# A change to a kernel

A Trainium2 kernel in raw Bass for eight cores. Each change is traced through the code before it is run; then its result is given, and at the end why.

## The inputs

From the reference program:

~~~python
kernel_name = 'mk_seq_postln_d1_jaxref_1024_821260'
def setup_inputs(seed: int = 0):
    np.random.seed(seed)
    _w = jnp.asarray
    def _L0_attn_setup():
        import jax, jax.numpy as jnp
        import numpy as np
        from math import sqrt
        DIM, RANK, NHEADS = (1024, 64, 16)
        B, T = (2, 2048)
        key = jax.random.key(seed)
        kx, kq, kk, kv = jax.random.split(key, 4)
        QK_a = sqrt(6.0 / (RANK + DIM))
        VO_a = sqrt(6.0 / (NHEADS * DIM + DIM))
        x = jax.random.normal(kx, (B, T, DIM), dtype=jnp.float32)
        Q = jax.random.uniform(kq, (NHEADS, RANK, DIM), jnp.float32, -QK_a, QK_a)
        K = jax.random.uniform(kk, (NHEADS, RANK, DIM), jnp.float32, -QK_a, QK_a)
        VO = jax.random.uniform(kv, (NHEADS, DIM, DIM), jnp.float32, -VO_a, VO_a)
        return {'x': x, 'Q': Q, 'K': K, 'VO': VO}
    _L0_attn_in = _L0_attn_setup()
    def _L0_ffn_setup():
        import jax, jax.numpy as jnp
        import numpy as np
        D_MODEL, D_FF, RANK = (1024, 4096, 256)
        B, S = (4, 4096)
        key = jax.random.key(seed)
        ks = jax.random.split(key, 7)
        return {'x': jax.random.normal(ks[0], (B, S, D_MODEL), dtype=jnp.float32), 'U1': jax.random.normal(ks[1], (D_MODEL, RANK), dtype=jnp.float32) * 0.02, 'V1': jax.random.normal(ks[2], (RANK, D_FF), dtype=jnp.float32) * 0.02, 'b1': jnp.zeros((D_FF,), dtype=jnp.float32), 'U2': jax.random.normal(ks[3], (D_FF, RANK), dtype=jnp.float32) * 0.02, 'V2': jax.random.normal(ks[4], (RANK, D_MODEL), dtype=jnp.float32) * 0.02, 'b2': jnp.zeros((D_MODEL,), dtype=jnp.float32)}
    _L0_ffn_in = _L0_ffn_setup()
    _d = {
        "L0_attn_x": _L0_attn_in["x"],
        "L0_attn_Q": _L0_attn_in["Q"],
        "L0_attn_K": _L0_attn_in["K"],
        "L0_attn_VO": _L0_attn_in["VO"],
        "L0_ffn_U1": _L0_ffn_in["U1"],
        "L0_ffn_V1": _L0_ffn_in["V1"],
        "L0_ffn_b1": _L0_ffn_in["b1"],
        "L0_ffn_U2": _L0_ffn_in["U2"],
        "L0_ffn_V2": _L0_ffn_in["V2"],
        "L0_ffn_b2": _L0_ffn_in["b2"],
    }
    _x0 = _d["L0_attn_x"]
    _d["L0_attn_x"] = jax.random.normal(jax.random.fold_in(jax.random.key(seed), 1), (4, 4096, 1024), dtype=_x0.dtype)
    del _x0
    return _d
~~~

## The kernel

This version passes the check below. Parts that the changes do not touch are left out, as marked.

~~~python
import contextlib
import numpy as np
import concourse.bass as bass
import concourse.mybir as mybir
from concourse.bass_utils import run_bass_kernel_spmd
F32 = mybir.dt.float32
BF = mybir.dt.bfloat16
ACT = mybir.ActivationFunctionType
ALU = mybir.AluOpType
D = 1024
T = 4096
TQ = 2048
NH = 16
R = 64
NB = 4
TB = 512
NTT = TB // 128
NUC = T // 128
NDC = D // 128
DFF = 4096
RK = 256
NFT = DFF // 128
EPS = 1e-5
QK_SCALE = 1.0 / 32.0
NM = NB * NH
NQ = 8 * NM
LEAD = 11
NST = 16
def build_nc():
    nc = bass.Bass("TRN2", target_bir_lowering=False)
    x = nc.dram_tensor("x", [T, D], F32, kind="ExternalInput").ap()
    q_in = nc.dram_tensor("q", [NH, R, D], F32, kind="ExternalInput").ap()
    k_in = nc.dram_tensor("k", [NH, R, D], F32, kind="ExternalInput").ap()
    vo_in = nc.dram_tensor("vo", [NH, D, D], F32, kind="ExternalInput").ap()
    u1_in = nc.dram_tensor("u1", [D, RK], F32, kind="ExternalInput").ap()
    v1_in = nc.dram_tensor("v1", [RK, DFF], F32, kind="ExternalInput").ap()
    b1_in = nc.dram_tensor("b1", [DFF], F32, kind="ExternalInput").ap()
    u2_in = nc.dram_tensor("u2", [DFF, RK], F32, kind="ExternalInput").ap()
    v2_in = nc.dram_tensor("v2", [RK, D], F32, kind="ExternalInput").ap()
    b2_in = nc.dram_tensor("b2", [D], F32, kind="ExternalInput").ap()
    xk_d = nc.dram_tensor("xk_d", [NH // 2, 2, 128, T // 2], BF, kind="Internal").ap()
    xq_d = nc.dram_tensor("xq_d", [NH // 2, 128, TQ], BF, kind="Internal").ap()
    h1_d = nc.dram_tensor("h1_d", [TQ, D], F32, kind="Internal").ap()
    hb_d = nc.dram_tensor("hb_d", [TQ, D], BF, kind="Internal").ap()
    y = nc.dram_tensor("y", [TQ, D], F32, kind="ExternalOutput").ap()
    sem = nc.alloc_semaphore
    with contextlib.ExitStack() as stA:
        x_tok = stA.enter_context(nc.sbuf_tensor("x_tok", [128, NUC * D], BF))
# ... lines 49 to 58 left out
        with contextlib.ExitStack() as stS:
            sb = lambda name, shape, dt: stS.enter_context(nc.sbuf_tensor(name, shape, dt))
# ... lines 61 to 66 left out
            pst = [stS.enter_context(nc.psum_tensor(f"pst{i}", [128, 1024], BF))
                   for i in range(2)]
            pp = [stS.enter_context(nc.psum_tensor(f"pp{i}", [128, 512], F32))
                  for i in range(4)]
            def tile_no(kind, i):
                if kind == "k":
                    return i
                if kind == "q":
                    return 12 + i
                return 8 + i if i < 4 else 16 + i
            def proj_no(kind, i, pr):
                n = 2 * i + (1 if kind == "q" else 0) if i < 4 else 4 + i
                return 8 * n + pr
# ... lines 80 to 95 left out
                def transpose_tile(n, src, col):
                    if n >= 2:
                        e.wait_ge(s_tpe, n - 1)
                    for dc in range(NDC):
                        tp = e.transpose(pst[n % 2].ap()[:, dc * 128:(dc + 1) * 128],
                                         src.ap()[:, col + dc * 128:col + (dc + 1) * 128],
                                         idn[:, :])
                        if dc == NDC - 1:
                            tp.then_inc(s_tp, 1)
                def x_tiles(i):
                    e.wait_ge(s_xld[i], 16)
                    for j in range(4):
                        transpose_tile(tile_no("x", 4 * i + j), x_tok, (4 * i + j) * D)
# ... lines 109 to 142 left out
            def scalar_s(e):
                def evict(n, dst, src):
                    e.wait_ge(s_tp, n + 1)
                    e.copy(dst, src).then_inc(s_tpe, 1)
                def x_evict(i):
                    if i >= 2:
                        e.wait_ge(s_pj, proj_no("q" if i - 2 < 4 else "k", i - 2, 7) + 1)
                    for j in range(4):
                        n = tile_no("x", 4 * i + j)
                        evict(n, xT[i % 2].ap().rearrange("p (dc t) -> p dc t", dc=NDC)[
                            :, :, j * 128:(j + 1) * 128],
                            pst[n % 2].ap().rearrange("p (dc t) -> p dc t", dc=NDC))
# ... lines 155 to 163 left out
            def vector_s(e):
                for i in range(8):
                    for kind in (["k", "q"] if i < 4 else ["k"]):
                        dst = xks[i % 2] if kind == "k" else xqs[i % 2]
                        for pr in range(8):
                            n = proj_no(kind, i, pr)
                            e.wait_ge(s_pj, n + 1)
                            if pr == 0 and i >= 2:
                                e.wait_ge((s_xks if kind == "k" else s_xqs)[i % 2],
                                          16 * (i // 2))
                            if kind == "k":
                                e.tensor_scalar_mul(dst.ap()[:, pr * 512:(pr + 1) * 512],
                                                    pp[n % 4].ap()[:, 0:512], QK_SCALE
                                                    ).then_inc(s_pje, 1)
                            else:
                                e.tensor_copy(dst.ap()[:, pr * 512:(pr + 1) * 512],
                                              pp[n % 4].ap()[:, 0:512]).then_inc(s_pje, 1)
# ... lines 181 to 210 left out
        s_Z = sem("s_Z")
        s_rz = sem("s_rz")
        s_tr = [sem("s_tr0"), sem("s_tr1")]
        s_attg = sem("s_attg")
        s_pTe = sem("s_pTe")
        s_vod = [sem("s_vod0"), sem("s_vod1")]
        s_vog = sem("s_vog")
        s_voe = sem("s_voe")
        s_xa = [sem(f"s_xa{tt}") for tt in range(NTT)]
        s_cst = sem("s_cst")
        s_bn1 = sem("s_bn1")
        s_ag1 = sem("s_ag1")
        s_eps1 = sem("s_eps1")
# ... lines 224 to 230 left out
        s_b2 = sem("s_b2")
        s_hT = [sem(f"s_hT{b}") for b in range(NB)]
        s_hrl = [sem("s_hrl0"), sem("s_hrl1")]
        s_hres = sem("s_hres")
# ... lines 235 to 239 left out
        s_q2e = sem("s_q2e")
        s_bn2 = sem("s_bn2")
        s_ag2 = sem("s_ag2")
        s_eps2 = sem("s_eps2")
        s_rs2 = sem("s_rs2")
        s_o = sem("s_o")
        s_y = [sem(f"s_y{b}") for b in range(NB)]
        with contextlib.ExitStack() as stH:
            sb = lambda name, shape, dt: stH.enter_context(nc.sbuf_tensor(name, shape, dt))
            ET = [sb("ET0", [128, NUC * TB], BF), sb("ET1", [128, NUC * TB], BF)]
            Es = [sb("Es0", [128, T], BF), sb("Es1", [128, T], BF)]
            xkh = [sb("xkh0", [128, T // 2], BF), sb("xkh1", [128, T // 2], BF)]
            xqh = [sb("xqh0", [128, TB], BF), sb("xqh1", [128, TB], BF)]
            vo_sb = sb("vo_sb", [128, 2 * NDC * 512], BF)
            pT = [sb("pT0", [128, NDC * TB], BF), sb("pT1", [128, NDC * TB], BF)]
            att = sb("att", [128, NTT * D], F32)
            nm = [sb("nm0", [128, NST], F32), sb("nm1", [128, NST], F32)]
            nM = sb("nM", [128, NST], F32)
            f0 = sb("f0", [128, NST], F32)
            z = [sb("z0", [128, NST], F32), sb("z1", [128, NST], F32)]
            Z = sb("Z", [128, NST], F32)
            rz = sb("rz", [128, NST], F32)
            h1b = sb("h1b", [128, D], BF)
            b1sb = sb("b1sb", [128, NFT], F32)
            bst = sb("bst", [128, 12], F32)
            mv = sb("mv", [128, 8], F32)
            rstd = sb("rstd", [128, 4], F32)
            negh = sb("negh", [128, 1], F32)
            U2sb = [Es[0], Es[1]]
            U1sb, V2sb = xkh[0], xkh[1]
            V1a = ET[0].ap()[:, 3 * 4096:4 * 4096]
            V1b = x_tok.ap()[:, 0:4096]
            hT = [ET[0].ap()[:, b * 4096:(b + 1) * 4096] for b in range(3)]
            hT.append(ET[1].ap()[:, 0:4096])
            h1b3 = ET[1].ap()[:, 4096:8192]
            hres = [x_tok.ap()[:, 4096:4096 + 8192].bitcast(F32),
                    x_tok.ap()[:, 12288:12288 + 8192].bitcast(F32)]
            b2row = x_tok.ap()[:, 20480:20480 + 2048].bitcast(F32)
            NHC = 6
            Hc = [x_tok.ap()[:, 22528 + 512 * i:22528 + 512 * (i + 1)] for i in range(NHC)]
            p1 = [x_tok.ap()[:, 25600 + 1024 * i:25600 + 1024 * (i + 1)] for i in range(2)]
            q2 = [x_tok.ap()[:, 27648 + 1024 * i:27648 + 1024 * (i + 1)] for i in range(2)]
            def res(b, tt):
                if b == 3:
                    return att.ap()[:, tt * D:(tt + 1) * D]
                return hres[b % 2][:, tt * D:(tt + 1) * D]
            def pv_no(kind, b, i):
                if kind == "u1":
                    return (0, 2, 4, 14)[b] + i
                return (6, 16, 24, 32)[b] + i
            ps_sc = stH.enter_context(nc.psum_tensor("ps_sc", [128, 2048], F32))
            pa = [stH.enter_context(nc.psum_tensor(f"pa{i}", [128, 512], F32))
                  for i in range(2)]
            pv = [stH.enter_context(nc.psum_tensor(f"pv{i}", [128, 512], F32))
                  for i in range(2)]
            def st(t, n):
                return t.ap()[:, n % NST:n % NST + 1]
            def es_half(n, half):
                return Es[n % 2].ap().rearrange("p (hf u) -> p hf u", hf=2)[
                    :, :, half * 1024:(half + 1) * 1024]
            sc_view = ps_sc.ap().rearrange("p (hf u) -> p hf u", hf=2)
            def ln1_normalise(e, b, tt):
                k = 4 * b + tt
                e.wait_ge(s_rs1, k + 1)
                a = att.ap()[:, tt * D:(tt + 1) * D]
                e.tensor_scalar(a, a, mv.ap()[:, 2 * tt:2 * tt + 1], rstd.ap()[:, tt:tt + 1],
                                ALU.subtract, ALU.mult).then_inc(s_h1, 1)
                e.wait_ge(s_h1, k + 1)
                if b < NB - 1:
                    if k >= 1:
                        e.wait_ge(s_hbst, 16 * k)
                    e.tensor_copy(h1b.ap()[:, :], a).then_inc(s_h1b, 1)
                else:
                    e.wait_ge(s_attg, 8 * NM)
                    e.tensor_copy(h1b3[:, tt * D:(tt + 1) * D], a).then_inc(s_h1b, 1)
            def tensor_a(e):
                def burst(q):
                    hd, tt, half = q // 8, (q % 8) // 2, q % 2
                    if q % 8 == 0:
                        e.wait_ge(s_hld[hd % 2], 64 * (hd // 2 + 1))
                    if q >= 1:
                        e.wait_ge(s_ex, q)
                    for c in range(2):
                        for hf in range(2):
                            r0 = 64 * hf
                            mm = e.matmul(
                                ps_sc.ap()[:, hf * 1024 + c * 512:hf * 1024 + c * 512 + 512],
                                xqh[hd % 2].ap()[r0:r0 + 64, tt * 128:(tt + 1) * 128],
                                xkh[hd % 2].ap()[r0:r0 + 64,
                                                 half * 1024 + c * 512:
                                                 half * 1024 + c * 512 + 512],
                                start=True, stop=True)
                            if c == 1:
                                mm.then_inc(s_sc, 1)
                def att_group(m, s):
# ... lines 335 to 340 left out
                    for uc in range(NUC):
                        mm = e.matmul(pa[gi % 2].ap()[:, 0:512],
                                      x_tok.ap()[:, uc * D + s * 128:uc * D + (s + 1) * 128],
                                      ET[m % 2].ap()[:, uc * 512:(uc + 1) * 512],
                                      start=(uc == 0), stop=(uc == NUC - 1))
                        if uc == NUC - 1:
                            mm.then_inc(s_attg, 1)
                def vo_group(m, s):
                    vi = 8 * m + s
                    tt, eh = s // 2, s % 2
                    if s == 0:
                        e.wait_ge(s_pTe, 8 * (m + 1))
                    if tt == 0:
                        e.wait_ge(s_vod[eh], 16 * (m + 1))
                    if vi >= 2:
                        e.wait_ge(s_voe, vi - 1)
                    for dc in range(NDC):
                        v0 = (eh * NDC + dc) * 512
                        mm = e.matmul(pv[vi % 2].ap()[:, 0:512],
                                      pT[m % 2].ap()[:, dc * 512 + tt * 128:
                                                     dc * 512 + (tt + 1) * 128],
                                      vo_sb.ap()[:, v0:v0 + 512],
                                      start=(dc == 0), stop=(dc == NDC - 1))
                        if dc == NDC - 1:
                            mm.then_inc(s_vog, 1)
                for q in range(LEAD):
                    burst(q)
                for m in range(NM + 1):
                    for s in range(8):
                        if m < NM:
                            att_group(m, s)
                        if m >= 1:
# ... lines 373 to 377 left out
            def tensor_ffn(e):
                def bank(n):
                    if n >= 2:
                        e.wait_ge(s_pve, n - 1)
                    else:
                        e.wait_ge(s_voe, 8 * NM - 1 + n)
                    return pv[n % 2].ap()[:, 0:512]
                def u1(b, rt):
                    if rt == 0:
                        e.wait_ge(s_hT[b], 64 if b == 3 else 16)
                        e.wait_ge(s_w[0], 16)
                    o = bank(pv_no("u1", b, rt))
                    for dc in range(NDC):
                        mm = e.matmul(o, U1sb.ap()[:, dc * RK + rt * 128:dc * RK + rt * 128 + 128],
                                      hT[b][:, dc * 512:(dc + 1) * 512],
                                      start=(dc == 0), stop=(dc == NDC - 1))
                        if dc == NDC - 1:
                            mm.then_inc(s_pvg, 1)
                def v1(F):
# ... lines 397 to 402 left out
                    if F >= 4:
                        e.wait_ge(s_gl, F - 3)
                    else:
                        e.wait_ge(s_ex, NQ)
                    w = V1a if ft < 16 else V1b
                    for rc in range(2):
                        c = rc * 2048 + (ft % 16) * 128
# ... lines 410 to 414 left out
                def u2(F):
                    b, ft = F // NFT, F % NFT
                    if ft == 0:
                        if b == 0:
                            e.wait_ge(s_w[3], 16)
                            e.wait_ge(s_w[4], 16)
                            e.wait_ge(s_pTe, 8 * NM)
                        else:
                            e.wait_ge(s_q2e, 2 * b)
# ... lines 424 to 429 left out
                def v2(b, i):
                    tt, dh = i // 2, i % 2
                    if i == 0:
                        e.wait_ge(s_q2e, 2 * (b + 1))
                        e.wait_ge(s_w[5], 16)
                    o = bank(pv_no("v2", b, i))
                    for r2 in range(2):
                        mm = e.matmul(o, q2[b % 2][:, r2 * 512 + tt * 128:r2 * 512 + tt * 128 + 128],
                                      V2sb.ap()[:, r2 * D + dh * 512:r2 * D + dh * 512 + 512],
                                      start=(r2 == 0), stop=(r2 == 1))
                        if r2 == 1:
                            mm.then_inc(s_pvg, 1)
# ... lines 442 to 445 left out
                for F in range(NB * NFT):
# ... lines 447 to 450 left out
                    if b < NB - 1 and ft in (4, 6):
                        u1(b + 1, (ft - 4) // 2)
                    if b >= 1 and ft >= 10 and ft % 2 == 0 and ft < 26:
                        v2(b - 1, (ft - 10) // 2)
                for i in range(8):
                    v2(NB - 1, i)
            def scalar_a(e):
                for q in range(NQ):
                    n, half = q // 2, q % 2
                    if half == 0:
                        if n >= 2:
                            e.wait_ge(s_tr[n % 2], 16 * (n // 2))
                        e.wait_ge(s_mx, q + 1)
                        bias = st(nm[0], n)
                    else:
                        e.wait_ge(s_nM, n + 1)
                        e.activation(st(f0, n), st(nm[0], n), ACT.Exp, bias=st(nM, n),
                                     scale=-1.0).then_inc(s_f, 1)
                        bias = st(nM, n)
                    e.activation(es_half(n, half), sc_view, ACT.Exp, bias=bias,
                                 accum_out=st(z[half], n)).then_inc(s_ex, 1)
                    if q >= LEAD:
                        m, s = (q - LEAD) // 8, (q - LEAD) % 8
                        turn = 8 * (m % NH) + s - 3
                        if m >= NH and 0 <= turn < 8:
                            b, tt = m // NH - 1, turn // 2
                            rows = slice(b * 512 + tt * 128, b * 512 + (tt + 1) * 128)
                            if turn % 2 == 0:
# ... lines 479 to 481 left out
                                e.dma_start(hb_d[rows, :], h1b.ap()[:, :]
                                            ).then_inc(s_hbst, 16)
                            else:
                                e.wait_ge(s_h1st, 16 * (4 * b + tt + 1))
                                nxt = slice((b + 1) * 512 + tt * 128, (b + 1) * 512 + (tt + 1) * 128)
                                e.dma_start(att.ap()[:, tt * D:(tt + 1) * D], x[nxt, :]
                                            ).then_inc(s_xa[tt], 16)
                e.wait_ge(s_b1, 16)
                e.wait_ge(s_attg, 8 * NM)
                for F in range(NB * NFT):
                    ft = F % NFT
                    e.wait_ge(s_hm, F + 1)
                    if F >= NHC:
                        e.wait_ge(s_u2, 2 * (F - NHC + 1))
                    e.activation(Hc[F % NHC], ps_sc.ap()[:, (F % 4) * 512:(F % 4) * 512 + 512],
                                 ACT.Gelu_apprx_tanh, bias=b1sb.ap()[:, ft:ft + 1]
                                 ).then_inc(s_gl, 1)
            def vector_a(e):
                def ln1_stats(b, tt, eh):
                    k = 4 * b + tt
                    e.wait_ge(s_voe, 8 * (NH * (b + 1) - 1) + 2 * tt + eh + 1)
                    e.bn_stats(bst.ap()[:, 6 * eh:6 * eh + 6],
                               att.ap()[:, tt * D + eh * 512:tt * D + eh * 512 + 512]
                               ).then_inc(s_bn1, 1)
                    if eh == 1:
                        e.wait_ge(s_bn1, 2 * (k + 1))
                        e.bn_aggr(mv.ap()[:, 2 * tt:2 * tt + 2], bst.ap()[:, 0:12]
                                  ).then_inc(s_ag1, 1)
                def ln1_norm(b, tt):
                    ln1_normalise(e, b, tt)
                def norm(n):
                    e.wait_ge(s_ex, 2 * n + 2)
                    e.scalar_tensor_tensor(st(Z, n), st(z[0], n), st(f0, n), st(z[1], n),
                                           ALU.mult, ALU.add).then_inc(s_Z, 1)
                    e.wait_ge(s_Z, n + 1)
                    e.reciprocal(st(rz, n), st(Z, n)).then_inc(s_rz, 1)
                def burst(q):
                    n, half = q // 2, q % 2
                    e.wait_ge(s_sc, 2 * (q + 1))
                    e.tensor_reduce(st(nm[half], n), ps_sc.ap()[:, :],
                                    axis=mybir.AxisListType.X, op=ALU.max, negate=True
                                    ).then_inc(s_mx, 1)
                    if half == 0:
                        if n >= 1:
                            norm(n - 1)
                    else:
                        e.wait_ge(s_mx, q + 1)
                        e.tensor_tensor(st(nM, n), st(nm[0], n), st(nm[1], n), ALU.min
                                        ).then_inc(s_nM, 1)
                        e.wait_ge(s_f, n + 1)
                        e.tensor_scalar(es_half(n, 0), es_half(n, 0), st(f0, n), None,
                                        ALU.mult).then_inc(s_rs, 1)
                        if q == NQ - 1:
                            norm(n)
                for q in range(LEAD):
                    burst(q)
                for m in range(NM + 1):
                    for s in range(8):
                        if m < NM:
                            gi = 8 * m + s
                            e.wait_ge(s_attg, gi + 1)
                            if m >= 2 and s == 0:
                                e.wait_ge(s_vog, 8 * (m - 1))
                            e.tensor_copy(pT[m % 2].ap()[:, s * 512:(s + 1) * 512],
                                          pa[gi % 2].ap()[:, 0:512]).then_inc(s_pTe, 1)
                        if m >= 1:
                            hv = m - 1
                            vi = 8 * hv + s
                            tt, eh = s // 2, s % 2
                            b, h = hv // NH, hv % NH
                            if h == 0 and b > 0 and s == 0:
                                ln1_norm(b - 1, 3)
                            e.wait_ge(s_vog, vi + 1)
                            if s == 0:
                                e.wait_ge(s_rz, 4 * (hv + 1))
                            a = att.ap()[:, tt * 1024 + eh * 512:tt * 1024 + eh * 512 + 512]
                            r = st(rz, 4 * hv + tt)
                            if h == 0 and eh == 0:
                                e.wait_ge(s_xa[tt], 16 * (b + 1))
                            elif h > 0:
                                e.wait_ge(s_voe, vi - 7)
                            e.scalar_tensor_tensor(a, pv[vi % 2].ap()[:, 0:512], r, a,
                                                   ALU.mult, ALU.add).then_inc(s_voe, 1)
                            if h == NH - 1:
                                ln1_stats(b, tt, eh)
                                if b < NB - 1 and eh == 0 and tt >= 1:
                                    ln1_norm(b, tt - 1)
                        q = 8 * m + s + LEAD
                        if q < NQ:
                            burst(q)
                vector_ffn(e)
            def vector_ffn(e):
                def u1_evict(b):
                    if b >= 2:
                        e.wait_ge(s_hm, NFT * (b - 1))
                    for rt in range(2):
                        n = pv_no("u1", b, rt)
                        e.wait_ge(s_pvg, n + 1)
                        e.tensor_copy(p1[b % 2][:, rt * 512:(rt + 1) * 512],
                                      pv[n % 2].ap()[:, 0:512]).then_inc(s_pve, 1)
                def q2_evict(b):
                    e.wait_ge(s_u2, 2 * NFT * (b + 1))
                    if b >= 2:
                        e.wait_ge(s_pvg, pv_no("v2", b - 2, 7) + 1)
                    for r2 in range(2):
                        e.tensor_copy(q2[b % 2][:, r2 * 512:(r2 + 1) * 512],
                                      pa[r2].ap()[:, 0:512]).then_inc(s_q2e, 1)
                def norm2(b, tt):
                    k = 4 * b + tt
                    e.wait_ge(s_rs2, k + 1)
                    r = res(b, tt)
                    e.tensor_scalar(r, r, mv.ap()[:, 2 * tt:2 * tt + 1], rstd.ap()[:, tt:tt + 1],
                                    ALU.subtract, ALU.mult).then_inc(s_o, 1)
                def v2_evict(b):
                    e.wait_ge(s_hres, 4 * (b + 1))
                    for i in range(8):
                        tt, dh = i // 2, i % 2
                        n = pv_no("v2", b, i)
                        k = 4 * b + tt
                        r = res(b, tt)[:, dh * 512:(dh + 1) * 512]
                        e.wait_ge(s_pvg, n + 1)
                        e.tensor_tensor(r, pv[n % 2].ap()[:, 0:512], r, ALU.add
                                        ).then_inc(s_pve, 1)
                        e.wait_ge(s_pve, n + 1)
                        e.bn_stats(bst.ap()[:, 6 * dh:6 * dh + 6], r).then_inc(s_bn2, 1)
                        if dh == 1:
                            e.wait_ge(s_bn2, 2 * (k + 1))
                            e.bn_aggr(mv.ap()[:, 2 * tt:2 * tt + 2], bst.ap()[:, 0:12]
                                      ).then_inc(s_ag2, 1)
                            if tt >= 1:
                                norm2(b, tt - 1)
                    norm2(b, 3)
                u1_evict(0)
                for tt in range(NTT):
                    ln1_normalise(e, NB - 1, tt)
                for b in range(NB):
                    if b >= 1:
                        q2_evict(b - 1)
                    if b < NB - 1:
                        u1_evict(b + 1)
                    if b >= 1:
                        v2_evict(b - 1)
                q2_evict(NB - 1)
                v2_evict(NB - 1)
            def sync_a(e):
                def load_head(hd):
                    b, h = hd // NH, hd % NH
                    pr, hh = h // 2, h % 2
                    if hd >= 2:
                        e.wait_ge(s_sc, 16 * (hd - 1))
                    for hf in range(2):
                        e.dma_start(xkh[hd % 2].ap()[hf * 64:hf * 64 + 64, :],
                                    xk_d[pr, hf, hh * 64:hh * 64 + 64, :]
                                    ).then_inc(s_hld[hd % 2], 16)
                        e.dma_start(xqh[hd % 2].ap()[hf * 64:hf * 64 + 64, :],
                                    xq_d[pr, hh * 64:hh * 64 + 64, b * 512:(b + 1) * 512]
                                    ).then_inc(s_hld[hd % 2], 16)
                load_head(0)
                load_head(1)
                for tt in range(NTT):
                    e.dma_start(att.ap()[:, tt * D:(tt + 1) * D], x[tt * 128:(tt + 1) * 128, :]
                                ).then_inc(s_xa[tt], 16)
                for hd in range(NM):
                    for tt in range(NTT):
                        n = 4 * hd + tt
                        if tt == 0 and hd >= 2:
                            e.wait_ge(s_attg, 8 * (hd - 1))
                        e.wait_ge(s_rs, n + 1)
                        e.wait_ge(s_ex, 2 * n + 2)
                        e.dma_start_transpose(
                            ET[hd % 2].ap().rearrange("p (uc t) -> p uc t", uc=NUC)[
                                :, :, tt * 128:(tt + 1) * 128],
                            Es[n % 2].ap()[:, :]).then_inc(s_tr[n % 2], 16)
                    if hd + 2 < NM:
                        load_head(hd + 2)
                e.wait_ge(s_attg, 8 * (NM - 1))
                for b in range(NB - 1):
                    e.wait_ge(s_hbst, 64 * (b + 1))
                    e.dma_start_transpose(hT[b].rearrange("p (dc t) -> p dc t", dc=NDC),
                                          hb_d[b * 512:(b + 1) * 512, :]).then_inc(s_hT[b], 16)
                e.wait_ge(s_attg, 8 * NM)
                def load_res(b):
                    e.dma_start(hres[b % 2].rearrange("p (tt d) -> p tt d", tt=NTT),
                                h1_d[b * 512:(b + 1) * 512, :].rearrange("(tt p) d -> p tt d", p=128)
                                ).then_inc(s_hrl[b % 2], 16)
                e.wait_ge(s_h1st, 64 * (NB - 1))
                load_res(0)
                load_res(1)
                for tt in range(NTT):
                    e.wait_ge(s_h1b, 4 * (NB - 1) + tt + 1)
                    e.dma_start_transpose(
                        hT[3].rearrange("p (dc t) -> p dc t", dc=NDC)[
                            :, :, tt * 128:(tt + 1) * 128],
                        h1b3[:, tt * D:(tt + 1) * D]).then_inc(s_hT[3], 16)
                for b in range(NB):
                    for tt in range(NTT):
                        e.wait_ge(s_o, 4 * b + tt + 1)
                        e.dma_start(y[b * 512 + tt * 128:b * 512 + (tt + 1) * 128, :], res(b, tt)
                                    ).then_inc(s_y[b], 16)
                    if b == 0:
                        e.wait_ge(s_y[0], 64)
                        load_res(2)
                for b in range(NB):
                    e.wait_ge(s_y[b], 64)
            def gpsimd_a(e):
                def root1(b, tt):
                    k = 4 * b + tt
                    e.wait_ge(s_ag1, k + 1)
                    r = rstd.ap()[:, tt:tt + 1]
                    e.tensor_scalar(r, mv.ap()[:, 2 * tt + 1:2 * tt + 2], EPS, None, ALU.add
                                    ).then_inc(s_eps1, 1)
                    e.wait_ge(s_eps1, k + 1)
                    e.tensor_tensor(r, r, negh.ap()[:, :], ALU.pow).then_inc(s_rs1, 1)
                def root2(b, tt):
                    k = 4 * b + tt
                    e.wait_ge(s_ag2, k + 1)
                    r = rstd.ap()[:, tt:tt + 1]
                    e.tensor_scalar(r, mv.ap()[:, 2 * tt + 1:2 * tt + 2], EPS, None, ALU.add
                                    ).then_inc(s_eps2, 1)
                    e.wait_ge(s_eps2, k + 1)
                    e.tensor_tensor(r, r, negh.ap()[:, :], ALU.pow).then_inc(s_rs2, 1)
                def add_b2(b):
                    if b < NB - 1:
                        e.wait_ge(s_hrl[b % 2], 16 * (b // 2 + 1))
                    for tt in range(NTT):
                        if b == NB - 1:
                            e.wait_ge(s_h1b, 4 * b + tt + 1)
                        e.tensor_tensor(res(b, tt), res(b, tt), b2row, ALU.add
                                        ).then_inc(s_hres, 1)
                e.memset(negh.ap()[:, :], -0.5).then_inc(s_cst, 1)
                e.wait_ge(s_cst, 1)
                e.dma_start(b1sb.ap(), b1_in.rearrange("(ft p) -> p ft", p=128),
                            allow_slow_non_contiguous=True).then_inc(s_b1, 16)
                for m in range(NM):
                    b = m // NH - 1
                    if m >= NH and m % NH == 0:
                        for tt in range(3):
                            root1(b, tt)
                    for eh in range(2):
                        if m >= 1:
                            e.wait_ge(s_vog, 8 * (m - 1) + 7 + eh)
                        e.dma_start(
                            vo_sb.ap()[:, eh * 4096:(eh + 1) * 4096].rearrange(
                                "p (dc e) -> p dc e", dc=NDC),
                            vo_in[m % NH, :, eh * 512:(eh + 1) * 512].rearrange(
                                "(dc p) e -> p dc e", p=128)).then_inc(s_vod[eh], 16)
                    if m >= NH and m % NH == 0:
                        root1(b, 3)
                e.wait_ge(s_sc, 2 * NQ)
                e.dma_start(U1sb.ap().rearrange("p (dc r) -> p dc r", dc=NDC),
                            u1_in.rearrange("(dc p) r -> p dc r", p=128)).then_inc(s_w[0], 16)
                e.dma_start(V2sb.ap().rearrange("p (rc d) -> p rc d", rc=2),
                            v2_in.rearrange("(rc p) d -> p rc d", p=128)).then_inc(s_w[5], 16)
                for k in range(2):
                    e.wait_ge(s_tr[k], 16 * 2 * NM)
                    e.dma_start(U2sb[k].ap().rearrange("p (fc r) -> p fc r", fc=16),
                                u2_in[k * 2048:(k + 1) * 2048, :].rearrange(
                                    "(fc p) r -> p fc r", p=128)).then_inc(s_w[3 + k], 16)
                e.wait_ge(s_attg, 8 * (NM - 1))
                e.dma_start(V1a.rearrange("p (rc f) -> p rc f", rc=2),
                            v1_in[:, 0:2048].rearrange("(rc p) f -> p rc f", p=128)
                            ).then_inc(s_w[1], 16)
                e.wait_ge(s_attg, 8 * NM)
                e.dma_start(V1b.rearrange("p (rc f) -> p rc f", rc=2),
                            v1_in[:, 2048:4096].rearrange("(rc p) f -> p rc f", p=128)
                            ).then_inc(s_w[2], 16)
                e.dma_start(b2row, b2_in.rearrange("(o d) -> o d", o=1).to_broadcast([128, D])
                            ).then_inc(s_b2, 16)
                for tt in range(NTT):
                    root1(NB - 1, tt)
                e.wait_ge(s_b2, 16)
                add_b2(0)
                add_b2(1)
                for tt in range(NTT):
                    root2(0, tt)
                add_b2(2)
                add_b2(3)
                for b in range(1, NB):
                    for tt in range(NTT):
                        root2(b, tt)
            with nc.Block() as blk:
# ... lines 763 to 766 left out
                blk.gpsimd(gpsimd_a)
    return nc
_cache = {}
def kernel(L0_attn_x, L0_attn_Q, L0_attn_K, L0_attn_VO,
           L0_ffn_U1, L0_ffn_V1, L0_ffn_b1, L0_ffn_U2, L0_ffn_V2, L0_ffn_b2):
    xs = np.ascontiguousarray(np.asarray(L0_attn_x, dtype=np.float32))
    Q = np.ascontiguousarray(np.asarray(L0_attn_Q, dtype=np.float32))
    K = np.ascontiguousarray(np.asarray(L0_attn_K, dtype=np.float32))
    VO = np.ascontiguousarray(np.asarray(L0_attn_VO, dtype=np.float32))
# ... lines 776 to 793 left out
    res = run_bass_kernel_spmd(nc, in_maps, core_ids=list(range(8)))
# ... lines 795 to 800 left out
~~~

## The check

Each version is built for the chip and then run in the instruction-level simulator with its race detector on. The run must end, and the outputs must be finite and agree with the reference within bounds. A version can fail by a data race, a semaphore race, a deadlock, NaN or inf, wrong values, a read of memory that it has not written, or a refusal by the build. The simulator fills memory that was never written with NaN and refuses most reads of bytes that still belong to an earlier tile.

## Change 1, to the kernel above

~~~diff
--- before.py
+++ after.py
@@ -243,6 +243,9 @@
         s_eps2 = sem("s_eps2")
         s_rs2 = sem("s_rs2")
         s_o = sem("s_o")
+        s_mr = sem("s_mr")
+        s_nmr = sem("s_nmr")
+        s_o3 = sem("s_o3")
         s_y = [sem(f"s_y{b}") for b in range(NB)]
         with contextlib.ExitStack() as stH:
             sb = lambda name, shape, dt: stH.enter_context(nc.sbuf_tensor(name, shape, dt))
@@ -250,7 +253,8 @@
             Es = [sb("Es0", [128, T], BF), sb("Es1", [128, T], BF)]
             xkh = [sb("xkh0", [128, T // 2], BF), sb("xkh1", [128, T // 2], BF)]
             xqh = [sb("xqh0", [128, TB], BF), sb("xqh1", [128, TB], BF)]
-            vo_sb = sb("vo_sb", [128, 2 * NDC * 512], BF)
+            vo_t = sb("vo_sb", [128, 2 * NDC * 512], BF)
+            vo_sb = vo_t.ap()
             pT = [sb("pT0", [128, NDC * TB], BF), sb("pT1", [128, NDC * TB], BF)]
             att = sb("att", [128, NTT * D], F32)
             nm = [sb("nm0", [128, NST], F32), sb("nm1", [128, NST], F32)]
@@ -261,17 +265,19 @@
             rz = sb("rz", [128, NST], F32)
             h1b = sb("h1b", [128, D], BF)
             b1sb = sb("b1sb", [128, NFT], F32)
-            bst = sb("bst", [128, 12], F32)
+            bst = sb("bst", [128, 24], F32)
             mv = sb("mv", [128, 8], F32)
             rstd = sb("rstd", [128, 4], F32)
             negh = sb("negh", [128, 1], F32)
+            nmr = sb("nmr", [128, 4], F32)
             U2sb = [Es[0], Es[1]]
             U1sb, V2sb = xkh[0], xkh[1]
-            V1a = ET[0].ap()[:, 3 * 4096:4 * 4096]
+            vo_last = ET[0].ap()[:, 0:8192]
+            hT = [ET[0].ap()[:, 8192:12288], ET[1].ap()[:, 0:4096],
+                  ET[1].ap()[:, 4096:8192], ET[1].ap()[:, 8192:12288]]
+            V1a = ET[0].ap()[:, 12288:16384]
             V1b = x_tok.ap()[:, 0:4096]
-            hT = [ET[0].ap()[:, b * 4096:(b + 1) * 4096] for b in range(3)]
-            hT.append(ET[1].ap()[:, 0:4096])
-            h1b3 = ET[1].ap()[:, 4096:8192]
+            h1b3 = ET[1].ap()[:, 12288:16384]
             hres = [x_tok.ap()[:, 4096:4096 + 8192].bitcast(F32),
                     x_tok.ap()[:, 12288:12288 + 8192].bitcast(F32)]
             b2row = x_tok.ap()[:, 20480:20480 + 2048].bitcast(F32)
@@ -279,6 +285,8 @@
             Hc = [x_tok.ap()[:, 22528 + 512 * i:22528 + 512 * (i + 1)] for i in range(NHC)]
             p1 = [x_tok.ap()[:, 25600 + 1024 * i:25600 + 1024 * (i + 1)] for i in range(2)]
             q2 = [x_tok.ap()[:, 27648 + 1024 * i:27648 + 1024 * (i + 1)] for i in range(2)]
+            def vo_step(m, s):
+                return (0, 1, 0, 1, 2, 3, 2, 3)[s], (0, 0, 1, 1, 1, 1, 0, 0)[s] ^ (m % 2)
             def res(b, tt):
                 if b == 3:
                     return att.ap()[:, tt * D:(tt + 1) * D]
@@ -347,10 +355,11 @@
                             mm.then_inc(s_attg, 1)
                 def vo_group(m, s):
                     vi = 8 * m + s
-                    tt, eh = s // 2, s % 2
+                    tt, eh = vo_step(m, s)
+                    w = vo_sb if m < NM - 1 else vo_last
                     if s == 0:
                         e.wait_ge(s_pTe, 8 * (m + 1))
-                    if tt == 0:
+                    if s in (0, 2):
                         e.wait_ge(s_vod[eh], 16 * (m + 1))
                     if vi >= 2:
                         e.wait_ge(s_voe, vi - 1)
@@ -359,7 +368,7 @@
                         mm = e.matmul(pv[vi % 2].ap()[:, 0:512],
                                       pT[m % 2].ap()[:, dc * 512 + tt * 128:
                                                      dc * 512 + (tt + 1) * 128],
-                                      vo_sb.ap()[:, v0:v0 + 512],
+                                      w[:, v0:v0 + 512],
                                       start=(dc == 0), stop=(dc == NDC - 1))
                         if dc == NDC - 1:
                             mm.then_inc(s_vog, 1)
@@ -496,16 +505,22 @@
                     e.activation(Hc[F % NHC], ps_sc.ap()[:, (F % 4) * 512:(F % 4) * 512 + 512],
                                  ACT.Gelu_apprx_tanh, bias=b1sb.ap()[:, ft:ft + 1]
                                  ).then_inc(s_gl, 1)
+                for tt in range(NTT):
+                    e.wait_ge(s_nmr, tt + 1)
+                    r = res(NB - 1, tt)
+                    e.activation(r, r, ACT.Identity, bias=nmr.ap()[:, tt:tt + 1],
+                                 scale=rstd.ap()[:, tt:tt + 1]).then_inc(s_o3, 1)
             def vector_a(e):
-                def ln1_stats(b, tt, eh):
-                    k = 4 * b + tt
-                    e.wait_ge(s_voe, 8 * (NH * (b + 1) - 1) + 2 * tt + eh + 1)
-                    e.bn_stats(bst.ap()[:, 6 * eh:6 * eh + 6],
+                def ln1_stats(b, s):
+                    tt, eh = vo_step(NH * (b + 1) - 1, s)
+                    b0 = 12 * (tt % 2)
+                    e.wait_ge(s_voe, 8 * (NH * (b + 1) - 1) + s + 1)
+                    e.bn_stats(bst.ap()[:, b0 + 6 * eh:b0 + 6 * eh + 6],
                                att.ap()[:, tt * D + eh * 512:tt * D + eh * 512 + 512]
                                ).then_inc(s_bn1, 1)
-                    if eh == 1:
-                        e.wait_ge(s_bn1, 2 * (k + 1))
-                        e.bn_aggr(mv.ap()[:, 2 * tt:2 * tt + 2], bst.ap()[:, 0:12]
+                    if s in (2, 3, 6, 7):
+                        e.wait_ge(s_bn1, 8 * b + s + 1)
+                        e.bn_aggr(mv.ap()[:, 2 * tt:2 * tt + 2], bst.ap()[:, b0:b0 + 12]
                                   ).then_inc(s_ag1, 1)
                 def ln1_norm(b, tt):
                     ln1_normalise(e, b, tt)
@@ -547,7 +562,7 @@
                         if m >= 1:
                             hv = m - 1
                             vi = 8 * hv + s
-                            tt, eh = s // 2, s % 2
+                            tt, eh = vo_step(hv, s)
                             b, h = hv // NH, hv % NH
                             if h == 0 and b > 0 and s == 0:
                                 ln1_norm(b - 1, 3)
@@ -556,16 +571,16 @@
                                 e.wait_ge(s_rz, 4 * (hv + 1))
                             a = att.ap()[:, tt * 1024 + eh * 512:tt * 1024 + eh * 512 + 512]
                             r = st(rz, 4 * hv + tt)
-                            if h == 0 and eh == 0:
+                            if h == 0:
                                 e.wait_ge(s_xa[tt], 16 * (b + 1))
-                            elif h > 0:
-                                e.wait_ge(s_voe, vi - 7)
+                            else:
+                                e.wait_ge(s_voe, 8 * (hv - 1) + (s ^ 2) + 1)
                             e.scalar_tensor_tensor(a, pv[vi % 2].ap()[:, 0:512], r, a,
                                                    ALU.mult, ALU.add).then_inc(s_voe, 1)
                             if h == NH - 1:
-                                ln1_stats(b, tt, eh)
-                                if b < NB - 1 and eh == 0 and tt >= 1:
-                                    ln1_norm(b, tt - 1)
+                                ln1_stats(b, s)
+                                if b < NB - 1 and s in (3, 4, 7):
+                                    ln1_norm(b, (3, 4, 7).index(s))
                         q = 8 * m + s + LEAD
                         if q < NQ:
                             burst(q)
@@ -603,14 +618,16 @@
                         e.tensor_tensor(r, pv[n % 2].ap()[:, 0:512], r, ALU.add
                                         ).then_inc(s_pve, 1)
                         e.wait_ge(s_pve, n + 1)
-                        e.bn_stats(bst.ap()[:, 6 * dh:6 * dh + 6], r).then_inc(s_bn2, 1)
+                        b0 = 12 * (tt % 2)
+                        e.bn_stats(bst.ap()[:, b0 + 6 * dh:b0 + 6 * dh + 6], r).then_inc(s_bn2, 1)
                         if dh == 1:
                             e.wait_ge(s_bn2, 2 * (k + 1))
-                            e.bn_aggr(mv.ap()[:, 2 * tt:2 * tt + 2], bst.ap()[:, 0:12]
+                            e.bn_aggr(mv.ap()[:, 2 * tt:2 * tt + 2], bst.ap()[:, b0:b0 + 12]
                                       ).then_inc(s_ag2, 1)
-                            if tt >= 1:
+                            if tt >= 1 and b < NB - 1:
                                 norm2(b, tt - 1)
-                    norm2(b, 3)
+                    if b < NB - 1:
+                        norm2(b, 3)
                 u1_evict(0)
                 for tt in range(NTT):
                     ln1_normalise(e, NB - 1, tt)
@@ -655,11 +672,14 @@
                     if hd + 2 < NM:
                         load_head(hd + 2)
                 e.wait_ge(s_attg, 8 * (NM - 1))
-                for b in range(NB - 1):
+                def load_hT(b):
                     e.wait_ge(s_hbst, 64 * (b + 1))
                     e.dma_start_transpose(hT[b].rearrange("p (dc t) -> p dc t", dc=NDC),
                                           hb_d[b * 512:(b + 1) * 512, :]).then_inc(s_hT[b], 16)
+                load_hT(0)
                 e.wait_ge(s_attg, 8 * NM)
+                load_hT(1)
+                load_hT(2)
                 def load_res(b):
                     e.dma_start(hres[b % 2].rearrange("p (tt d) -> p tt d", tt=NTT),
                                 h1_d[b * 512:(b + 1) * 512, :].rearrange("(tt p) d -> p tt d", p=128)
@@ -675,7 +695,10 @@
                         h1b3[:, tt * D:(tt + 1) * D]).then_inc(s_hT[3], 16)
                 for b in range(NB):
                     for tt in range(NTT):
-                        e.wait_ge(s_o, 4 * b + tt + 1)
+                        if b < NB - 1:
+                            e.wait_ge(s_o, 4 * b + tt + 1)
+                        else:
+                            e.wait_ge(s_o3, tt + 1)
                         e.dma_start(y[b * 512 + tt * 128:b * 512 + (tt + 1) * 128, :], res(b, tt)
                                     ).then_inc(s_y[b], 16)
                     if b == 0:
@@ -700,6 +723,13 @@
                                     ).then_inc(s_eps2, 1)
                     e.wait_ge(s_eps2, k + 1)
                     e.tensor_tensor(r, r, negh.ap()[:, :], ALU.pow).then_inc(s_rs2, 1)
+                    if b == NB - 1:
+                        e.wait_ge(s_rs2, k + 1)
+                        c = nmr.ap()[:, tt:tt + 1]
+                        e.tensor_tensor(c, mv.ap()[:, 2 * tt:2 * tt + 1], r, ALU.mult
+                                        ).then_inc(s_mr, 1)
+                        e.wait_ge(s_mr, tt + 1)
+                        e.tensor_scalar(c, c, -1.0, None, ALU.mult).then_inc(s_nmr, 1)
                 def add_b2(b):
                     if b < NB - 1:
                         e.wait_ge(s_hrl[b % 2], 16 * (b // 2 + 1))
@@ -712,20 +742,26 @@
                 e.wait_ge(s_cst, 1)
                 e.dma_start(b1sb.ap(), b1_in.rearrange("(ft p) -> p ft", p=128),
                             allow_slow_non_contiguous=True).then_inc(s_b1, 16)
-                for m in range(NM):
+                def load_vo(m, eh, w):
+                    e.dma_start(
+                        w[:, eh * 4096:(eh + 1) * 4096].rearrange("p (dc e) -> p dc e", dc=NDC),
+                        vo_in[m % NH, :, eh * 512:(eh + 1) * 512].rearrange(
+                            "(dc p) e -> p dc e", p=128)).then_inc(s_vod[eh], 16)
+                load_vo(0, 0, vo_sb)
+                load_vo(0, 1, vo_sb)
+                for m in range(1, NM - 1):
                     b = m // NH - 1
-                    if m >= NH and m % NH == 0:
-                        for tt in range(3):
-                            root1(b, tt)
-                    for eh in range(2):
-                        if m >= 1:
-                            e.wait_ge(s_vog, 8 * (m - 1) + 7 + eh)
-                        e.dma_start(
-                            vo_sb.ap()[:, eh * 4096:(eh + 1) * 4096].rearrange(
-                                "p (dc e) -> p dc e", dc=NDC),
-                            vo_in[m % NH, :, eh * 512:(eh + 1) * 512].rearrange(
-                                "(dc p) e -> p dc e", p=128)).then_inc(s_vod[eh], 16)
-                    if m >= NH and m % NH == 0:
+                    ln = m >= NH and m % NH == 0
+                    if ln:
+                        root1(b, 0)
+                        root1(b, 1)
+                    e.wait_ge(s_vog, 8 * (m - 1) + 6)
+                    load_vo(m, m % 2, vo_sb)
+                    if ln:
+                        root1(b, 2)
+                    e.wait_ge(s_vog, 8 * (m - 1) + 8)
+                    load_vo(m, 1 - m % 2, vo_sb)
+                    if ln:
                         root1(b, 3)
                 e.wait_ge(s_sc, 2 * NQ)
                 e.dma_start(U1sb.ap().rearrange("p (dc r) -> p dc r", dc=NDC),
@@ -738,6 +774,8 @@
                                 u2_in[k * 2048:(k + 1) * 2048, :].rearrange(
                                     "(fc p) r -> p fc r", p=128)).then_inc(s_w[3 + k], 16)
                 e.wait_ge(s_attg, 8 * (NM - 1))
+                load_vo(NM - 1, 1, vo_last)
+                load_vo(NM - 1, 0, vo_last)
                 e.dma_start(V1a.rearrange("p (rc f) -> p rc f", rc=2),
                             v1_in[:, 0:2048].rearrange("(rc p) f -> p rc f", p=128)
                             ).then_inc(s_w[1], 16)
~~~

### Trace

1. The diff, hunk by hunk.
- New semaphores `s_mr`, `s_nmr`, `s_o3`.
- `vo_sb` becomes an access pattern of `vo_t`. `bst` grows to 24 columns, and `nmr` [128,4] is new.
- ET is recarved: `vo_last`=ET0[0:8192], hT0=ET0[8192:12288], V1a=ET0[12288:16384]. ET1 holds hT1, hT2, hT3 and `h1b3`, 4096 columns each.
- `vo_step` gives a new (tt, eh) order. `vo_group` waits on `s_vod` at s 0 and 2, and head 63 reads `vo_last`.
- Scalar gets four Identity activations for block 3. Vector drops `norm2` there.
- `ln1_stats`, `ln1_norm` and the accumulate waits follow the new order, and `bst` alternates halves.
- Sync moves hT1 and hT2 behind `s_attg` 512. The last y stores wait on `s_o3`.
- Gpsimd: `root2` adds nmr. VO loads are reordered, and head 63's load moves after the U2 loads.

2. Step order. For even m, s=0..7 gives (0,0),(1,0),(0,1),(1,1),(2,1),(3,1),(2,0),(3,0). For odd m each eh flips. The previous head's slot for the same (tt, eh) is s^2: m odd s=0 is (0,1), and even m has (0,1) at s=2. For s=4, odd gives (2,0), and even has it at s=6. `8 * (hv - 1) + (s ^ 2) + 1` names exactly that eviction.

3. Is each VO half free when reloaded? At m=1, `load_vo(1, 1, vo_sb)` waits for vog 6. Head 0 uses eh 1 at s=2..5, so it is finished with it. The eh 0 half waits for vog 8. At m=62, eh 0 waits for vog 494 and head 61 (odd) uses eh 0 at s=2..5; eh 1 waits for 496. Both halves are free.

4. LN1 at hv=15 (odd). Aggregates come at s=2 (tt0), 3 (tt1), 6 (tt2), 7 (tt3), with bn1 waits 3, 4, 7, 8. At s=4, tt2 writes half 0 after tt0's aggregate has been issued on the same in-order queue, and later waits keep the halves apart. Can gpsimd and vector block each other? Gpsimd runs root1(0), root1(1), vog 126, load, root1(2), vog 128, load, root1(3). Vector needs rs1 1 at s=3, 2 at s=4, 3 at s=7, and 4 at the next m's s=0. Each is reachable, because vog 126 needs only group s=5.

5. Scalar's LN1 turns. Turn 0 follows exp 142, and vector puts norm 0 at s=3 before burst 142. Norm 1 at s=4 needs hbst 16, which turn 0 issues after exp 142. Turn 4 follows exp 146, whose burst follows norm 2 at s=7. Norm 3 needs hbst 48 from turn 4. Head 16 needs xa[1] at m=17, s=1, and turn 3 (exp 145) supplies it. xa[3] is needed at s=5, and turn 7 runs at exp 149 (s=2). No cycle forms. Lines 479 to 481 (the h1 store) are left out.

6. ET lifetimes. ET0 is last written by head 62's transposes and last read by att_group(62,7), that is attg 504. `vo_last`, V1a and hT0 all wait for 504. ET1 is read until attg 512; hT1, hT2, hT3 and `h1b3` wait for 512. No carved ranges overlap, and head 63's reads stay in columns 0 to 8191.

7. Block 3 output. `root2(3,tt)` waits for ag2, writes rstd, waits for rs2, forms mean*rstd, waits `s_mr`, negates, and increments `s_nmr`. Scalar then reads rstd, nmr and att. Vector's last read of that row (`bn_stats`) is covered by bn2 before the aggregate that raises ag2. The activation gives r*rstd − mean*rstd, with [128,1] pointers for scale and bias, which the Trainium skill's ScalarE page allows. The store waits for `s_o3`. rstd from block 2 was read before ag2 of block 3. Values are right.

8. Space: the large H buffers are 65536+65536+16384+8192+2048+16384+16384+16384+2048 = 208896 bytes, plus about 0.8 KiB of statistics with the 64 added bytes. The usable space of about 208 KiB leaves about 3 KiB. idn is not counted; growth is 64 bytes.

9. Can head 63's load be issued while head 62's load on the same semaphore is unfinished? Formerly each load waited on `s_vog` of the head before, and a vog group follows PE's `s_vod` wait for that load. Now the load of 63 follows only `e.wait_ge(s_attg, 8 * (NM - 1))`, attg 504. PE runs att_group(62,7) and then vo_group(61,7) at m=62. vo_group(62,0), the first wait for head 62's VO, comes at m=63. So attg 504 is reached before any instruction has waited for load 62.

10. The other gpsimd waits in between. Load 62 eh 1 is issued after vog 496. Then come `s_sc` 1024, U1, V2, `s_tr[k]` 2048, U2 and attg 504. The last burst is q=511 at m=62, s=4 (496+4+11), before vog 496. Its exponentials and transposes do not depend on VO of head 62. Sync's transposes for head 63 wait for attg 496. None of these waits implies that load 62 completed.

11. Consequence. PE waits for `s_vod[1]` ≥ 16*63 = 1008 at vo_group(62,2), and for `s_vod[0]` ≥ 1008 at vo_group(62,0). Load 62 raises each from 992 to 1008, and load 63 raises it to 1024, with both able to be in flight. The Trainium skill's DMA page states that two DMAs in flight on one semaphore can satisfy the first one's count with the second's early engine completions, and that completion is not FIFO per issuing engine. Eight increments of load 62 plus eight of load 63 meet 1008 while part of `vo_sb` is stale. The destinations differ, so there is no write overlap, but the wait no longer identifies its load.

12. Could anything later repair this? PE's wait at head 63 for 1024 covers both loads, but head 62's matmuls have already read. Gpsimd never waits on `s_vod`. The window is real: each half is a 2 MiB fp32 source, several microseconds, while the gpsimd waits in between can already be met.

13. Weighing. Order, lifetimes, LN1 and the block 3 output close. The one open fault is the wait on `s_vod` at 1008, which increments of two loads can meet. The forecast is a semaphore race reported at head 62's VO waits. The remaining doubt is whether the detector treats one queue's DMAs as ordered.

Verdict before the run: it fails with a semaphore race (chance of passing: 24 in 100).

### Result

The version failed with a semaphore race.

~~~text
SemaphoreRace: PE (I-25889) waits for semaphore $135 s_vod1 >= 1008, which can be met by Pool (I-36806) (incremented it to 1008) and also by Pool (I-36815) (incremented it to 1024): on hardware the wait may pass after either.
~~~

## Trying a fix

Steps 9 to 11 found it: `$135 s_vod1 >= 1008` is PE's wait for head 62, I-36806 is load 62, and I-36815 is load 63. Pool must wait for 1008 on each `s_vod` before reloading, which orders the uncounted increments after the counted ones.

~~~diff
--- before.py
+++ after.py
@@ -775,5 +775,7 @@
                                     "(fc p) r -> p fc r", p=128)).then_inc(s_w[3 + k], 16)
                 e.wait_ge(s_attg, 8 * (NM - 1))
+                e.wait_ge(s_vod[1], 16 * (NM - 1))
                 load_vo(NM - 1, 1, vo_last)
+                e.wait_ge(s_vod[0], 16 * (NM - 1))
                 load_vo(NM - 1, 0, vo_last)
                 e.dma_start(V1a.rearrange("p (rc f) -> p rc f", rc=2),
~~~

Each increment from 1008 to 1024 now follows all those that PE's wait counts, on both halves. Both awaited loads are already issued and depend on nothing Pool does later, so no cycle forms. Counts and space stay unchanged, and `vo_last` keeps its place. The remaining risk is a fault hidden by the first report, in the block 3 activation or in left-out lines; the printed orders close, so a pass is likely. Chance of passing: 90 in 100.

The patched version passed the check.

The passing run confirms the two Pool waits: the increments that take each `s_vod` from 1008 to 1024 now follow those that PE counts for head 62. The patched version was not run on a chip. The patch cures the fault. It gives up the overlap of loads 62 and 63 on each half, and holds Pool's later instructions behind load 62. `s_vod0` had the same slip and is mended too; neither wait was tested alone.

## Why change 1 failed

The rule is that a wait on a count needs later increments of the same semaphore to be ordered after the wait, or after the increments that it counts. In the passing kernel `e.wait_ge(s_vog, 8 * (m - 1) + 7 + eh)` did this: PE issues those matmul groups after its own `s_vod` waits for the previous head.

A chip is exposed too: the Trainium skill's DMA page reports that engine completions of a later DMA on a shared semaphore can fill an earlier one's count, with stale reads observed on trn2. Here the matmuls could read part of an older head's VO; not run.

The trace in hindsight. The forecast before the run was right, and steps 9 to 11 decided it; they hold. The doubt left in step 13, whether the detector treats one queue's DMAs as ordered, is answered by the message: it does not order these two. With Pool's two waits added, the patched version passed.

To carry over. When a DMA load is moved from behind a wait that implied the previous load on its semaphore had landed, check that the new wait implies the same, or the two loads' increments can meet one count.
